# A change to a kernel

A Trainium2 kernel in raw Bass. Each change is traced through the code before it is run; then its result is given, and at the end why.

## The inputs

From the reference program:

~~~python
kernel_name = 'mk_conv_seq_d1_conv_nchw64_949f32'
~~~

The reference program's inputs, by name, type and shape:

~~~text
x: float32 [8, 64, 161, 400]
L0_conv_log_dt: float32 [161]
L0_conv_log_A_real: float32 [161, 32]
L0_conv_A_imag: float32 [161, 32]
L0_conv_C_re: float32 [161, 32]
L0_conv_C_im: float32 [161, 32]
L0_conv_Dskip: float32 [161]
L0_conv_Wout: float32 [322, 161]
L0_conv_bout: float32 [322]
L0_conv_w0: float32 [1, 64, 161, 1]
L0_conv_b0: float32 [1, 64, 161, 1]
L0_conv_w1: float32 [1, 64, 161, 1]
L0_conv_b1: float32 [1, 64, 161, 1]
L0_conv_Wg: float32 [64, 64, 1, 1]
L0_conv_bg: float32 [64]
L0_conv_Wi: float32 [64, 64, 1, 1]
L0_conv_bi: float32 [64]
L0_conv_Wc: float32 [64, 64, 3, 1]
L0_conv_bc: float32 [64]
~~~

## The kernel

This version passes the check below. Parts that the changes do not touch are left out, as marked.

~~~python
from contextlib import ExitStack
import concourse.bass as bass
from concourse import mybir
F32 = mybir.dt.float32
F32R = mybir.dt.float32r
BF16 = mybir.dt.bfloat16
ACT = mybir.ActivationFunctionType
ALU = mybir.AluOpType
AX = mybir.AxisListType
P = 128
B, C, F, T = 8, 64, 161, 400
NS = 32
PAIRS = (F + 1) // 2
GP = 4
NG = -(-PAIRS // GP)
PER_B = T // P
TAIL = T - PER_B * P
NCHUNK = B * PER_B
XSLOTS = 7
XUNITS = [(0, 2), (2, 2), (4, 3)]
OSLOTS = 3
H0 = 128
HR = F - H0
KR = 3 * HR + 2
LG = 4
NLG = C // LG
NSUB = C // 2
O2 = 2 * F
NTOT = C * F
SPLITS = [(0, 0), (0, 1), (0, 2), (1, 0), (1, 1), (2, 0)]
NSP = len(SPLITS)
K_MEAN, K_STD, K_ONE = 0, NSP, 2 * NSP
WIN = P - 32
LN1, LN2 = 10, 5
LN = LN1 + LN2
EARLY = 6
VSLOTS = 4
SLAG = 3
LEAD = 2
TWO_PI = 6.283185307179586
assert TAIL * B == P and NG % XSLOTS == 0 and NG % OSLOTS == 0
def pairs_of(g):
    return min(GP, PAIRS - g * GP)
def freqs_of(g):
    return min(2 * GP, F - g * 2 * GP)
def conv_seq_program(nc, x, log_dt, log_A_real, A_imag, C_re, C_im, Dskip, Wout, bout, w0, b0, w1, b1,
                     Wg, bg, Wi, bi, Wc, bc, out):
    ctx = ExitStack()
    with ctx:
        def sb(name, shape, dt=F32):
            return ctx.enter_context(nc.sbuf_tensor(name, shape, dt))
        def sem(name):
            return ctx.enter_context(nc.semaphore(name))
# ... lines 54 to 58 left out
        parts = sb("parts", [P, 8, GP * P], F32R)
        def groups_in(at, n):
            return parts[:, at:at + n, :].rearrange("p s (i t) -> p s i t", i=GP)
        zh, zl = groups_in(0, 2), groups_in(2, 2)
        zrT = groups_in(4, 2)
        vh, vl = groups_in(0, VSLOTS), groups_in(VSLOTS, VSLOTS)
        OEND = OSLOTS * GP * P
        turn = sb("turn", [P, OEND + 12 * F // 2 + 2 * LG * KR])
        def piece(at, pattern, **sizes):
            n = 1
            for v in sizes.values():
                n *= v
            return turn[:, at:at + n].rearrange(pattern, **sizes)
        zr = piece(OEND + 4 * F, "p (s c k) -> p s c k", s=2, c=LG, k=KR)
        sig = piece(OEND, "p (s c f) -> p s c f", s=2, c=2, f=F)
        glu = [piece(at, "p (c f) -> p c f", c=2, f=F)
               for at in (OEND + 2 * LG * KR + 4 * F, 0)]
        x1c = piece(0, "p (s n t) -> p s n t", s=2, n=GP, t=P)
        gate = piece(2 * GP * P, "p (s w) -> p s w", s=2, w=GP * P)
        oring = piece(0, "p (s n t) -> p s n t", s=OSLOTS, n=GP, t=P)
        vw = piece(OEND, "p (s n t) -> p s n t", s=2, n=GP, t=P)
# ... lines 80 to 87 left out
        half = sb("half", [P, 1])
        Lsrc = sb("Lsrc", [P, 224], BF16)
        Lt = sb("Lt", [P, 4, P], BF16)
        G = sb("G", [P, PAIRS, P])
        Wib = sb("Wib", [P, P])
        Wh = sb("Wh", [P, O2], F32R)
        Wl = sb("Wl", [P, O2], F32R)
        Wr = sb("Wr", [KR, O2], F32R)
        Wself_h, Wself_l = sb("Wself_h", [P, P], F32R), sb("Wself_l", [P, P], F32R)
        Wprev_h, Wprev_l = sb("Wprev_h", [P, P], F32R), sb("Wprev_l", [P, P], F32R)
        Rg = sb("Rg", [P, (NG // 4) * GP * P + P * pairs_of(NG - 1)], BF16)
        Rw = sb("Rw", [P, GP * P], BF16)
        w1c = sb("w1c", [P, PAIRS])
# ... lines 101 to 103 left out
        ps = ctx.enter_context(nc.psum_tensor("ps", [P, 8, 512], F32))
        zf = z[:, :, :].rearrange("p a b -> p (a b)")
        xf = x1[:, :, :].rearrange("p a b -> p (a b)")
        used = {"x": 0, "z": 0}
        def scratch(where, a, b=None):
            n = a * (b or 1)
            at = used[where]
            used[where] += n
            assert used[where] <= C * F
            piece = (xf if where == "x" else zf)[:, at:at + n]
            return piece.rearrange("p (a b) -> p a b", a=a) if b else piece
# ... lines 115 to 124 left out
        w0c, b0c, b1c = (scratch("x", PAIRS) for _ in range(3))
        WgL, WiL, WgT = scratch("x", P), scratch("x", P), scratch("x", C)
        WcL, WcT = scratch("x", 6 * C), scratch("x", 3, C)
        WoL, WoR, boL, bc2 = scratch("x", 3, F), scratch("x", 3, KR), scratch("x", 3), scratch("x", 1)
        Gb = scratch("z", GP, P)
        mA, mB, mI = scratch("z", P + WIN), scratch("z", P + WIN), scratch("z", P)
        one1 = scratch("z", 2)
        Wself, Wprev = scratch("x", P), scratch("x", P)
        bg1, bi1 = scratch("x", C), scratch("x", C)
        bgrow, birow = scratch("x", 2 * GP, C), scratch("x", 2 * GP, C)
# ... lines 135 to 138 left out
        kdram = nc.dram_tensor("kdram", [F, C * C], F32, kind="Internal").ap()
        xtail = nc.dram_tensor("xtail", [C * F, P], F32, kind="Internal").ap()
# ... lines 141 to 143 left out
        s_kd = sem("s_kd")
# ... lines 145 to 152 left out
        s_rows = sem("s_rows")
        s_wT = sem("s_wT")
        s_gb = sem("s_gb")
        s_gbu = sem("s_gbu")
        s_rg = sem("s_rg")
        s_rgev = sem("s_rgev")
        s_ob = sem("s_ob")
# ... lines 160 to 180 left out
        s_LT = sem("s_LT")
        s_Lt = sem("s_Lt")
        s_x1T = sem("s_x1T")
        s_x1c = sem("s_x1c")
        s_gw = sem("s_gw")
        s_gate = sem("s_gate")
        s_v = sem("s_v")
# ... lines 188 to 195 left out
        s_oev = sem("s_oev")
        s_st = [sem(f"s_st{i}") for i in range(OSLOTS)]
        OEV = 1
        def conv_bank(g):
            return g % 2 if g in (2, 3) else 2 + g % 2
        block = ctx.enter_context(nc.Block())
        def unit_of(g):
            return [u for u, (slot, n) in enumerate(XUNITS) if slot <= g % XSLOTS < slot + n][0]
        def x_landed(j, g):
            return j * (32 * (NG // XSLOTS)) + 32 * (g // XSLOTS + 1)
        def out_halves(g):
            q0, n = g * GP, pairs_of(g)
            return [(max(q0, 1), n - (q0 == 0)), (q0, n)]
        def stored(j, groups, slot, tail):
            a_chunk = 32 * (NG // OSLOTS)
            mine = [sum(n for _, n in out_halves(i)) if tail else 2 for i in range(slot, NG, OSLOTS)]
            return j * a_chunk + OEV + 16 * sum(mine[:groups])
        @block.sync
        def _(sp):
            def halves(dst, src):
                sp.dma_start(dst[:, 0, :], src[0:P, :]).then_inc(s_par, 16)
                sp.dma_start(dst[0:HR, 1, :], src[P:F, :]).then_inc(s_par, 16)
            sp.wait_ge(s_zero, 1)
            for dst, src in ((lAr, log_A_real), (Aim, A_imag), (Cr, C_re), (Ci, C_im)):
                halves(dst, src)
            for dst, src in ((ldt, log_dt), (dsk, Dskip)):
                col = src.rearrange("(h a) -> h a", a=1)
                sp.dma_start(dst[:, 0:1], col[0:P, :]).then_inc(s_par, 16)
                sp.dma_start(dst[0:HR, 1:2], col[P:F, :]).then_inc(s_par, 16)
            for dst, src in ((WgL, Wg), (WiL, Wi)):
                for h in range(2):
# ... lines 227 to 242 left out
            def load_x(src, start, row, u, r, j):
                slot, n = XUNITS[u]
                g = r * XSLOTS + slot
                nf = sum(freqs_of(g + i) for i in range(n))
                sp.wait_ge(s_xt, NG * j + g + n)
                dst = xring[:, slot:slot + n, :, :].rearrange("p s m t -> p (s m) t")
                for h in range(2):
                    m = (nf + 1 - h) // 2
                    part = bass.AP(src.tensor, start + (2 * GP * g + h) * row, [[F * row, C], [2 * row, m], [1, P]])
                    sp.dma_start(dst[64 * h:64 * h + 64, 0:m, :], part).then_inc(s_x[u], 16)
# ... lines 253 to 274 left out
            for s in range(OSLOTS):
                sp.wait_ge(s_st[s], stored(NCHUNK, NG // OSLOTS, s, True))
        @block.gpsimd
        def _(pool):
            done = [0]
            def step(ins):
                done[0] += 1
                ins.then_inc(s_pset, 1)
                pool.wait_ge(s_pset, done[0])
            step(pool.memset(ident[:, :], 0.0))
            step(pool.affine_select(out=ident[:, :], in_=ident[:, :], compare_op=ALU.not_equal, fill=1.0,
                                    base=0, pattern=[[-1, P]], channel_multiplier=1))
            step(pool.tensor_copy(identb[:, :], ident[:, :]))
            step(pool.memset(half[:, :], 0.5))
            pool.wait_ge(s_ready, 1)
            def chunk(j):
                def low(i):
                    pool.wait_ge(s_zhi, NLG * j + i + 1)
                    pool.tensor_tensor(zr[:, (i + 1) % 2, :, HR:2 * HR], z[:, LG * i:LG * i + LG, H0:F],
                                       zr[:, (i + 1) % 2, :, 0:HR], ALU.subtract).then_inc(s_zr, 1)
                def add(s):
                    pool.wait_ge(s_glu, NSUB * j + s + 1)
                    dst = x1[:, 0:F, 2 * s:2 * s + 2]
                    pool.tensor_tensor(dst, dst, glu[s % 2].rearrange("p c f -> p f c"),
                                       ALU.add).then_inc(s_add, 1)
                low(0)
                low(1)
                for i in range(NLG):
                    if i + 2 < NLG:
                        low(i + 2)
                    add(2 * i)
                    add(2 * i + 1)
                for at in (0, LN1):
                    pool.wait_ge(s_ln, LN * j + at + 2)
                    pool.tensor_tensor(std[:, :], var_n[:, :], half[:, :], ALU.pow).then_inc(s_std, 1)
                for g in range(NG):
                    n = pairs_of(g)
                    pool.wait_ge(s_vh, NG * j + g + 1)
                    pool.tensor_tensor(vl[:, g % VSLOTS, 0:n, :], vw[:, g % 2, 0:n, :],
                                       vh[:, g % VSLOTS, 0:n, :].bitcast(F32), ALU.subtract).then_inc(s_vl, 1)
            with pool.Fori(0, NCHUNK + 1) as j:
                chunk(j)
        @block.scalar
        def _(act):
# ... lines 319 to 326 left out
            def gelu(j, g):
                nf = freqs_of(g)
                act.wait_ge(s_conv, NG * j + g + 1)
                act.activation(z[:, :, 2 * GP * g:2 * GP * g + nf],
                               ps[:, conv_bank(g), 0:C * nf].rearrange("p (h l) -> p l h", h=nf),
                               ACT.Gelu).then_inc(s_gelu, 1)
            def x_tokens(j, g):
                nf = freqs_of(g)
                act.wait_ge(s_xt, NG * j + g + 1 + XSLOTS)
                act.activation(xf[:, 2 * GP * C * g:2 * GP * C * g + C * nf], ps[:, 6 + g % 2, 0:C * nf],
                               ACT.Copy).then_inc(s_xtev, 1)
            def store(b, k, g):
                j = NCHUNK if b is None else b * PER_B + k
                act.wait_ge(s_oev, NG * j + g + 1 + OEV)
                for h, (q, n) in enumerate(out_halves(g)):
                    src = oring[64 * h:64 * h + 64, g % OSLOTS, q - GP * g:q - GP * g + n, :]
                    f0 = 2 * q - 1 + h
                    if b is not None:
                        dst = bass.AP(out.tensor, b * (C * F * T) + k * P + f0 * T, [[F * T, C], [2 * T, n], [1, P]])
                        act.dma_start(dst, src).then_inc(s_st[g % OSLOTS], 16)
                        continue
                    for i in range(n):
                        dst = bass.AP(out.tensor, (f0 + 2 * i) * T + PER_B * P,
                                      [[F * T, C], [C * F * T, B], [1, TAIL]])
                        act.dma_start(dst, src[:, i, :].rearrange("c (b t) -> c b t", b=B))\
                           .then_inc(s_st[g % OSLOTS], 16)
            def mixing(j, still=None):
                def sigmoid(s):
                    act.wait_ge(s_y, NSUB * j + s + 1)
                    if s >= 2:
                        act.wait_ge(s_glu, NSUB * j + s - 1)
                    bank = 6 - 2 * (s % 2)
                    act.activation(sig[:, s % 2, :, :], ps[:, bank:bank + 2, F:O2], ACT.Sigmoid).then_inc(s_sig, 1)
                def last_parts(i):
                    if i >= 2:
                        act.wait_ge(s_rT, NLG * j + i - 1)
                    src = z[:, LG * i:LG * i + LG, H0:F]
                    if i == 0:
                        act.wait_ge(s_gelu, NG * j + NG)
                    act.activation(zr[:, (i + 1) % 2, :, 0:HR].bitcast(F32R), src, ACT.Copy)
                    act.activation(zr[:, (i + 1) % 2, :, 2 * HR:3 * HR], src, ACT.Copy).then_inc(s_zhi, 1)
                last_parts(0)
                act.wait_ge(s_vl, NG * j + OEV)
                last_parts(1)
                for i in range(NLG + 1):
                    if i < NLG:
                        act.wait_ge(s_zT, NLG * j + i + 1)
                        if i >= 2:
                            act.wait_ge(s_y, NSUB * j + 2 * i - 2)
                        act.activation(zh[:, i % 2, :, :], ps[:, 2 + i % 2, :].rearrange("p (l t) -> p l t", l=LG),
                                       ACT.Copy).then_inc(s_zh, 1)
                        act.wait_ge(s_rT, NLG * j + i + 1)
                        act.activation(zrT[0:KR, i % 2, :, :],
                                       ps[0:KR, i % 2, :].rearrange("p (l t) -> p l t", l=LG),
                                       ACT.Copy).then_inc(s_zrT, 1)
                        if i + 2 < NLG:
                            last_parts(i + 2)
                    if still and i < SLAG:
                        store(*still, NG - SLAG + i)
                    if i >= 1:
                        sigmoid(2 * i - 2)
                        sigmoid(2 * i - 1)
            def gating(j):
                def x1_copy(g):
                    n = pairs_of(g)
                    act.wait_ge(s_x1T, NG * j + g + 1)
                    if g >= 2:
                        act.wait_ge(s_gw, NG * j + g - 1)
                    act.activation(x1c[:, g % 2, 0:n, :], ps[:, g % 2, 0:P * n].rearrange("p (n t) -> p n t", n=n),
                                   ACT.Copy).then_inc(s_x1c, 1)
                def gate_of(q):
                    w = C * freqs_of(q)
                    act.wait_ge(s_gw, NG * j + q + 1)
                    if q >= 2:
                        act.wait_ge(s_v, NG * j + q - 1)
                    act.activation(gate[:, q % 2, 0:w], ps[:, 4 + q % 2, 0:w], ACT.Sigmoid,
                                   scale=rstd[:, 0:1]).then_inc(s_gate, 1)
                for s in range(OSLOTS):
                    act.wait_ge(s_st[s], stored(j, 0, s, False))
                x1_copy(0)
                x1_copy(1)
                for g in range(2, NG + 2):
                    if g < NG:
                        x1_copy(g)
                    gate_of(g - 2)
            def last_phase(b, k):
                j = NCHUNK if b is None else b * PER_B + k
                early = EARLY if b is not None else 0
                def high(g):
                    n = pairs_of(g)
                    act.wait_ge(s_vw, NG * j + g + 1)
                    if g >= VSLOTS:
                        act.wait_ge(s_o, NG * j + g - VSLOTS + 2)
                    act.activation(vh[:, g % VSLOTS, 0:n, :], vw[:, g % 2, 0:n, :], ACT.Copy).then_inc(s_vh, 1)
                for g in range(early):
                    gelu(j + 1, g)
                for g in range(NG):
                    high(g)
                    if early and g >= 1:
                        x_tokens(j + 1, g - 1)
                    if early <= g + LEAD - 1 < NG and early:
                        gelu(j + 1, g + LEAD - 1)
                    if g >= SLAG:
                        store(b, k, g - SLAG)
                if early:
                    x_tokens(j + 1, NG - 1)
                if b is None:
                    for g in range(NG - SLAG, NG):
                        store(b, k, g)
# ... lines 436 to 448 left out
        def _(pe):
# ... lines 450 to 461 left out
                pe.matmul(ps[:, 4, 2 * i:2 * i + 2], pmask[0:1, i, :], one1[0:1, :], start=True, stop=True)
            pe.matmul(ps[:, 5, :], mI[0:1, :], birow[0:1, :, :].rearrange("p a b -> p (a b)"), start=True,
                      stop=True).then_inc(s_wT, 1)
            for s in range(-(-NG // 4)):
                groups = range(4 * s, min(4 * s + 4, NG))
                if s >= 2:
                    pe.wait_ge(s_rgev, s - 1)
                for g in groups:
                    n = pairs_of(g)
                    o = ps[:, 6 + s % 2, 0:P * n]
                    at = WIN - 32 * (g % 4)
                    pe.wait_ge(s_gb, g + 1)
                    pe.matmul(o, mA[:, at:at + P], G[:, GP * g:GP * g + n, :].rearrange("p a b -> p (a b)"),
                              start=(g == groups[0]), stop=False, skip_group_check=True)
                    pe.matmul(o, mB[0:1, at:at + P], bgrow[0:1, 0:2 * n, :].rearrange("p a b -> p (a b)"),
                              start=False, stop=False, skip_group_check=True)
                    pe.matmul(o, mB[:, at:at + P], Gb[:, 0:n, :].rearrange("p a b -> p (a b)"),
                              start=False, stop=(g == groups[-1]), skip_group_check=True).then_inc(s_gbu, 1)
            pe.matmul(ps[:, 0, 0:PAIRS], Wself[:, :], b1c, start=True, stop=False, skip_group_check=True)
            pe.matmul(ps[:, 0, 1:PAIRS], Wprev[:, :], b1c[:, 0:PAIRS - 1], start=False, stop=True,
                      skip_group_check=True).then_inc(s_ob, 1)
            pe.wait_ge(s_ready, 1)
            def s4d(j, g):
                pe.wait_ge(s_t, 2 * NG * j + 2 * g + 2)
                pe.wait_ge(s_x[unit_of(g)], x_landed(j, g))
                if g >= 4:
                    pe.wait_ge(s_gelu, NG * j + (g - 1 if g >= 6 else g - 3))
                for i in range(pairs_of(g)):
                    ins = pe.matmul(ps[:, conv_bank(g), P * i:P * i + P], xring[:, g % XSLOTS, i, :],
                                    tring[:, g % 3, i, :], start=True, stop=True)
                ins.then_inc(s_conv, 1)
            def x_tokens(j, g):
                if g >= 2:
                    pe.wait_ge(s_xtev, NG * j + g - 1)
                for i in range(pairs_of(g)):
                    ins = pe.transpose(ps[:, 6 + g % 2, P * i:P * i + P], xring[:, g % XSLOTS, i, :], ident[:, :])
                ins.then_inc(s_xt, 1)
            def chunk(j, tail):
                pe.wait_ge(s_gelu, NG * j + NG)
                for i in range(NLG + 1):
                    if i < NLG:
# ... lines 503 to 512 left out
                        for c in range(LG):
                            ins = pe.transpose(ps[0:KR, i % 2, P * c:P * c + P], zr[:, (i + 1) % 2, c, :],
                                               ident[:, :])
                        ins.then_inc(s_rT, 1)
                    if i >= 1:
                        k = (i - 1) % 2
                        pe.wait_ge(s_zl, NLG * j + i)
                        for s in (2 * i - 2, 2 * i - 1):
# ... lines 521 to 524 left out
                            if s >= 2:
                                pe.wait_ge(s_glu, NSUB * j + s - 1)
                            for c in range(2):
                                o = ps[:, 6 - 2 * (s % 2) + c, 0:O2]
# ... lines 529 to 534 left out
                                ins = pe.matmul(o, zrT[0:KR, k, l, :], Wr[:, :], start=False, stop=True)
                            ins.then_inc(s_y, 1)
                early = EARLY if not tail else 0
                for g in range(min(early, 2)):
                    s4d(j + 1, g)
                pe.wait_ge(s_add, NSUB * j + NSUB)
                def x1_channels(g):
                    if g >= 2:
                        pe.wait_ge(s_x1c, NG * j + g - 1)
                    for i in range(pairs_of(g)):
                        f = 2 * (GP * g + i)
                        ins = pe.transpose(ps[:, g % 2, P * i:P * i + P], xf[:, C * f:C * f + P], ident[:, :])
                    ins.then_inc(s_x1T, 1)
                def gate_products(k):
                    pe.wait_ge(s_x1c, NG * j + k + 1)
                    if k == 0:
                        pe.wait_ge(s_glu, NSUB * j + NSUB)
                    if k >= 2:
                        pe.wait_ge(s_v, NG * j + k - 1)
                    for i in range(pairs_of(k)):
                        pe.matmul(ps[:, 4 + k % 2, P * i:P * i + P], x1c[:, k % 2, i, :], G[:, GP * k + i, :],
                                  start=(i == 0), stop=False, skip_group_check=True)
                        pe.matmul(ps[:, 6 + k % 2, P * i:P * i + P], x1c[:, k % 2, i, :], Wib[:, :],
                                  start=(i == 0), stop=False, skip_group_check=True)
                def rank_one(k):
                    w = P * pairs_of(k)
                    pe.matmul(ps[:, 4 + k % 2, 0:w], Lt[:, k % 4, :], Rg[:, GP * P * (k // 4):GP * P * (k // 4) + w],
                              start=False, stop=True, skip_group_check=True)
                    pe.matmul(ps[:, 6 + k % 2, 0:w], Lt[:, 0, :], Rw[:, 0:w],
                              start=False, stop=True, skip_group_check=True).then_inc(s_gw, 1)
                x1_channels(0)
                x1_channels(1)
                gate_products(0)
                gate_products(1)
                pe.wait_ge(s_ln, LN * j + LN1)
                for q in range(4):
                    at = WIN - 32 * q
                    ins = pe.transpose(ps[:, 0, 0:256].bitcast(BF16)[:, P * q:P * q + P],
                                       Lsrc[:, at:at + P], identb[:, :])
                ins.then_inc(s_LT, 1)
                pe.wait_ge(s_Lt, j + 1)
                rank_one(0)
# ... lines 577 to 583 left out
                def v_channels(g):
                    pe.wait_ge(s_n, NG * j + g + 1)
                    if g >= 2:
                        pe.wait_ge(s_vw, NG * j + g - 1)
                    for i in range(pairs_of(g)):
                        f = 2 * (GP * g + i)
                        ins = pe.transpose(ps[:, g % 2, P * i:P * i + P], xf[:, C * f:C * f + P], ident[:, :])
                    ins.then_inc(s_vT, 1)
                def conv(k):
                    n = pairs_of(k)
# ... lines 594 to 606 left out
                    for m, (cols, w, v) in enumerate(work):
                        ins = pe.matmul(cols, w[:, :], v.rearrange("p n t -> p (n t)"), start=(m == 0),
                                        stop=(m == len(work) - 1), skip_group_check=True)
                    ins.then_inc(s_o, 1)
                if early:
                    pe.wait_ge(s_x1c, NG * j + NG)
                for g in range(2, early - 1):
                    s4d(j + 1, g)
                if early:
# ... lines 616 to 636 left out
        def _(dve):
            done = [0]
            def step(ins):
                done[0] += 1
                ins.then_inc(s_set, 1)
                dve.wait_ge(s_set, done[0])
            def tt(o, a, b, op):
                step(dve.tensor_tensor(o, a, b, op))
            def ts(o, a, s1, s2, op0, op1=ALU.bypass):
                step(dve.tensor_scalar(o, a, s1, s2, op0, op1) if s2 is not None
                     else dve.tensor_scalar(o, a, s1, None, op0))
            def stt(o, a, s, b, op0, op1):
                step(dve.scalar_tensor_tensor(out=o, in0=a, scalar=s, in1=b, op0=op0, op1=op1))
            add, sub, mul = ALU.add, ALU.subtract, ALU.mult
            dve.memset(xf, 0.0).then_inc(s_zero, 1)
            step(dve.memset(zf, 0.0))
            step(dve.memset(tring[:, :, :, :], 0.0))
            step(dve.memset(G[:, :, :], 0.0))
            step(dve.memset(toep[64:P, PAIRS - 1, :], 0.0))
            for m in (Wib, Lsrc, w1c):
                step(dve.memset(m[:, :], 0.0))
            step(dve.memset(Lsrc[:, WIN + K_ONE:WIN + K_ONE + 3], 1.0))
            step(dve.memset(mA[:, WIN + K_MEAN:WIN + K_MEAN + NSP], -1.0))
            step(dve.memset(mB[:, WIN + K_STD:WIN + K_STD + NSP], 1.0))
            step(dve.memset(mI[:, K_ONE:K_ONE + 3], 1.0))
            step(dve.memset(one1, 1.0))
            dve.memset(ms[:, :], 0.0).then_inc(s_xt, XSLOTS)
# ... lines 664 to 773 left out
            tt(Wl[:, :], ps[:, 2, 0:O2], Wh[:, :].bitcast(F32), sub)
            step(dve.tensor_copy(Wr[:, :], ps[0:KR, 3, 0:O2]))
            step(dve.tensor_copy(pm, ps[:, 4, 0:6:2]))
            for h in range(2):
                r = slice(C * h, C * h + C)
                tt(G[r, :, r], WgT[r, :].unsqueeze(1).to_broadcast([C, PAIRS, C]),
                   w0c[r, :].unsqueeze(2).to_broadcast([C, PAIRS, C]), mul)
            def split(bank, w, dst):
                src = ps[:, bank, 0:w]
                step(dve.tensor_copy(hb[0][:, 0:w], src))
                tt(sa[:, 0:w], src, hb[0][:, 0:w], sub)
                step(dve.tensor_copy(hb[1][:, 0:w], sa[:, 0:w]))
                tt(sb_[:, 0:w], sa[:, 0:w], hb[1][:, 0:w], sub)
                step(dve.tensor_copy(hb[2][:, 0:w], sb_[:, 0:w]))
                ts(sa[:, 0:w], hb[0][:, 0:w], pm[:, 0:1], None, mul)
                stt(sc[:, 0:w], hb[1][:, 0:w], pm[:, 1:2], sa[:, 0:w], mul, add)
                return dve.scalar_tensor_tensor(out=dst, in0=hb[2][:, 0:w], scalar=pm[:, 2:3], in1=sc[:, 0:w],
                                                op0=mul, op1=add)
            step(split(5, P * GP, Rw[:, :]))
            for g in range(NG):
                n = pairs_of(g)
                if g >= 1:
                    dve.wait_ge(s_gbu, g)
                for h in range(2):
                    r = slice(C * h, C * h + C)
                    ins = dve.tensor_tensor(Gb[r, 0:n, r], WgT[r, :].unsqueeze(1).to_broadcast([C, n, C]),
                                            b0c[r, GP * g:GP * g + n].unsqueeze(2).to_broadcast([C, n, C]), mul)
                    if h == 0:
                        step(ins)
                ins.then_inc(s_gb, 1)
                if g % 4 == 3 or g == NG - 1:
                    w = P * (GP if g % 4 == 3 else n)
                    dve.wait_ge(s_gbu, g + 1)
                    split(6 + (g // 4) % 2, w, Rg[:, GP * P * (g // 4):GP * P * (g // 4) + w]).then_inc(s_rgev, 1)
                    dve.wait_ge(s_rgev, g // 4 + 1)
            dve.wait_ge(s_ob, 1)
            ts(obias[:, :], ps[:, 0, 0:PAIRS], bc2, None, add)
            step(dve.memset(zr[:, 1, :, 3 * HR:KR], 1.0))
            dve.memset(xf[:, C * F:], 0.0).then_inc(s_ready, 1)
            dve.wait_ge(s_ready, 1)
            dve.wait_ge(s_toep, 32)
            def toeplitz(j, g):
                n = pairs_of(g)
                if g >= 3:
                    dve.wait_ge(s_conv, NG * j + g - 2)
                for h in range(2):
                    dve.tensor_copy(tring[64 * h:64 * h + 64, g % 3, 0:n, 64 * h:64 * h + 64],
                                    toep[64 * h:64 * h + 64, GP * g:GP * g + n, :]).then_inc(s_t, 1)
            def chunk(j, tail):
                early = EARLY if not tail else 0
                def bn1(s):
                    dve.wait_ge(s_add, NSUB * j + s + 1)
                    dve.bn_stats(stats[:, s, :], x1[:, 0:F, 2 * s:2 * s + 2]).then_inc(s_bn1, 1)
                for i in range(NLG + 1):
                    if i < NLG:
                        dve.wait_ge(s_zh, NLG * j + i + 1)
                        if i >= 2:
                            dve.wait_ge(s_y, NSUB * j + 2 * i - 2)
                        dve.tensor_tensor(zl[:, i % 2, :, :], ps[:, 2 + i % 2, :].rearrange("p (l t) -> p l t", l=LG),
                                          zh[:, i % 2, :, :].bitcast(F32), sub).then_inc(s_zl, 1)
                    if i == 1:
                        dve.wait_ge(s_st[0], stored(j, 0, 0, False))
                    if 4 <= i < 4 + min(early, 3):
                        toeplitz(j + 1, i - 4)
                    if i >= 1:
                        for s in (2 * i - 2, 2 * i - 1):
                            dve.wait_ge(s_sig, NSUB * j + s + 1)
                            if s >= 2:
                                dve.wait_ge(s_add, NSUB * j + s - 1)
                            bank = 6 - 2 * (s % 2)
                            dve.tensor_tensor(glu[s % 2], ps[:, bank:bank + 2, 0:F], sig[:, s % 2, :, :],
# ... lines 845 to 849 left out
                at = [LN * j]
                def ln_step(ins):
                    at[0] = at[0] + 1
                    ins.then_inc(s_ln, 1)
                    dve.wait_ge(s_ln, at[0])
                def std_of(nstats, roots, meanwhile=None):
                    ln_step(dve.bn_aggr(mv[:, :], stats[:, 0:nstats, :]))
                    ln_step(dve.tensor_scalar(var_n[:, :], mv[:, 1:2], float(NTOT) / (NTOT - 1), None, mul))
                    if meanwhile:
                        meanwhile()
                    dve.wait_ge(s_std, roots)
                    ln_step(dve.tensor_scalar(ms[:, 1:2], std[:, :], 1e-8, None, add))
                    ln_step(dve.reciprocal(rstd[:, :], ms[:, 1:2]))
                dve.wait_ge(s_ready, 1)
                dve.wait_ge(s_bn1, NSUB * j + NSUB)
                std_of(NSUB, 2 * j + 1)
                ln_step(dve.tensor_copy(ms[:, 0:1], mv[:, 0:1]))
                fac = Lsrc[:, WIN:WIN + 2 * NSP].rearrange("p (m k) -> p m k", m=2)
                rest = ms[:, :]
# ... lines 869 to 878 left out
                def bn2(g):
                    dve.wait_ge(s_v, NG * j + g + 1)
                    v = xf[:, 2 * GP * C * g:2 * GP * C * g + C * freqs_of(g)]
                    dve.bn_stats(stats[:, g, :], v).then_inc(s_bn2, 1)
                for g in range(NG):
                    if early and g in (1, 2):
                        toeplitz(j + 1, g + 2)
                    w = C * freqs_of(g)
                    dve.wait_ge(s_gate, NG * j + g + 1)
                    dve.tensor_tensor(xf[:, 2 * GP * C * g:2 * GP * C * g + w], ps[:, 6 + g % 2, 0:w],
                                      gate[:, g % 2, 0:w], mul).then_inc(s_v, 1)
                    if g >= 1:
                        bn2(g - 1)
                bn2(NG - 1)
# ... lines 893 to 896 left out
                def norm(g):
                    v = xf[:, 2 * GP * C * g:2 * GP * C * g + C * freqs_of(g)]
                    dve.tensor_scalar(v, v, rstd[:, 0:1], nmr[:, 0:1], mul, add).then_inc(s_n, 1)
# ... lines 900 to 932 left out
_NAMES = ["log_dt", "log_A_real", "A_imag", "C_re", "C_im", "Dskip", "Wout", "bout", "w0", "b0", "w1", "b1",
          "Wg", "bg", "Wi", "bi", "Wc", "bc"]
def kernel(**inputs):
# ... lines 936 to 941 left out
    for name in ["x"] + ["L0_conv_" + n for n in _NAMES]:
        a = _np.ascontiguousarray(inputs[name])
        arrays[f"in_{name}_dram"] = a
        args.append(nc.dram_tensor(f"in_{name}_dram", a.shape, _mybir.dt.from_np(a.dtype),
                                   kind="ExternalInput").ap())
    out = nc.dram_tensor("out_dram", (B, C, F, T), F32, kind="ExternalOutput").ap()
# ... lines 948 to 951 left out
~~~

## The check

Each version is built for the chip and then run in the instruction-level simulator with its race detector on. The run must end, and the outputs must be finite and agree with the reference within bounds. A version can fail by a data race, a semaphore race, a deadlock, NaN or inf, wrong values, a read of memory that it has not written, or a refusal by the build. The simulator fills memory that was never written with NaN and refuses most reads of bytes that still belong to an earlier tile. The race detector takes semaphore waits and drains, with what follows from them, as order. Queue order serves between TensorE's matmuls and transposes, except in the row-tile case below; on another engine it does not order a compute instruction's write after an earlier compute instruction's read, whatever the distance. It also counts as data races, when nothing orders them, two engines on one PSUM bank and 32-partition quadrant, reads included; two matmuls from different row tiles of one tiling mode into one bank and quadrant; and two Pool instructions in which different Q7 cores both read or both write the same 16 partitions, the cores being counted from each operand's start partition. A wait on an engine's compute instruction covers its earlier compute instructions. Most reads of SBUF or PSUM bytes last written under another tensor's name are refused, padding included.

## Change 1, to the kernel above

~~~diff
--- before.py
+++ after.py
@@ -18,6 +18,7 @@
 NCHUNK = B * PER_B
 XSLOTS = 7
 XUNITS = [(0, 2), (2, 2), (4, 3)]
+GSLOTS = 3
 OSLOTS = 3
 H0 = 128
 HR = F - H0
@@ -61,6 +62,7 @@
             return parts[:, at:at + n, :].rearrange("p s (i t) -> p s i t", i=GP)
         zh, zl = groups_in(0, 2), groups_in(2, 2)
         zrT = groups_in(4, 2)
+        x1h, x1l = groups_in(0, 2), groups_in(2, 2)
         vh, vl = groups_in(0, VSLOTS), groups_in(VSLOTS, VSLOTS)
         OEND = OSLOTS * GP * P
         turn = sb("turn", [P, OEND + 12 * F // 2 + 2 * LG * KR])
@@ -73,7 +75,6 @@
         sig = piece(OEND, "p (s c f) -> p s c f", s=2, c=2, f=F)
         glu = [piece(at, "p (c f) -> p c f", c=2, f=F)
                for at in (OEND + 2 * LG * KR + 4 * F, 0)]
-        x1c = piece(0, "p (s n t) -> p s n t", s=2, n=GP, t=P)
         gate = piece(2 * GP * P, "p (s w) -> p s w", s=2, w=GP * P)
         oring = piece(0, "p (s n t) -> p s n t", s=OSLOTS, n=GP, t=P)
         vw = piece(OEND, "p (s n t) -> p s n t", s=2, n=GP, t=P)
@@ -88,8 +89,9 @@
         half = sb("half", [P, 1])
         Lsrc = sb("Lsrc", [P, 224], BF16)
         Lt = sb("Lt", [P, 4, P], BF16)
-        G = sb("G", [P, PAIRS, P])
-        Wib = sb("Wib", [P, P])
+        G = sb("G", [P, PAIRS, C])
+        gates = sb("gates", [P, 2 * GSLOTS * GP + 2, P], F32R)
+        GH, GL, WIH, WIL = 0, GSLOTS * GP, 2 * GSLOTS * GP, 2 * GSLOTS * GP + 1
         Wh = sb("Wh", [P, O2], F32R)
         Wl = sb("Wl", [P, O2], F32R)
         Wr = sb("Wr", [KR, O2], F32R)
@@ -126,7 +128,8 @@
         WgL, WiL, WgT = scratch("x", P), scratch("x", P), scratch("x", C)
         WcL, WcT = scratch("x", 6 * C), scratch("x", 3, C)
         WoL, WoR, boL, bc2 = scratch("x", 3, F), scratch("x", 3, KR), scratch("x", 3), scratch("x", 1)
-        Gb = scratch("z", GP, P)
+        Gb = zf[:, 0:PAIRS * C].rearrange("p (a b) -> p a b", a=PAIRS)
+        Wib = scratch("z", P)
         mA, mB, mI = scratch("z", P + WIN), scratch("z", P + WIN), scratch("z", P)
         one1 = scratch("z", 2)
         Wself, Wprev = scratch("x", P), scratch("x", P)
@@ -153,7 +156,6 @@
         s_rows = sem("s_rows")
         s_wT = sem("s_wT")
         s_gb = sem("s_gb")
-        s_gbu = sem("s_gbu")
         s_rg = sem("s_rg")
         s_rgev = sem("s_rgev")
         s_ob = sem("s_ob")
@@ -181,7 +183,10 @@
         s_LT = sem("s_LT")
         s_Lt = sem("s_Lt")
         s_x1T = sem("s_x1T")
-        s_x1c = sem("s_x1c")
+        s_x1h = sem("s_x1h")
+        s_x1l = sem("s_x1l")
+        s_gh = sem("s_gh")
+        s_gl = sem("s_gl")
         s_gw = sem("s_gw")
         s_gate = sem("s_gate")
         s_v = sem("s_v")
@@ -196,6 +201,12 @@
         s_oev = sem("s_oev")
         s_st = [sem(f"s_st{i}") for i in range(OSLOTS)]
         OEV = 1
+        def gate_bank(g, m):
+            w = min(P, C * freqs_of(g))
+            banks = ps[:, 4 + 2 * (g % 2):6 + 2 * (g % 2), :].rearrange("p b (i m c) -> p (b i) m c", i=2, m=2)
+            return banks[:, 0:pairs_of(g), m, 0:w]
+        def by_pair(a, g):
+            return a.rearrange("p (n w) -> p n w", n=pairs_of(g))
         def conv_bank(g):
             return g % 2 if g in (2, 3) else 2 + g % 2
         block = ctx.enter_context(nc.Block())
@@ -297,14 +308,29 @@
                     dst = x1[:, 0:F, 2 * s:2 * s + 2]
                     pool.tensor_tensor(dst, dst, glu[s % 2].rearrange("p c f -> p f c"),
                                        ALU.add).then_inc(s_add, 1)
+                def gate_low(g):
+                    at, n = GP * (g % GSLOTS), pairs_of(g)
+                    for h in range(2):
+                        r = slice(C * h, C * h + C)
+                        pool.wait_ge(s_gh, 2 * NG * j + 2 * g + h + 1)
+                        if g or h:
+                            pool.wait_ge(s_gl, 2 * NG * j + 2 * g + h)
+                        pool.tensor_tensor(gates[r, GL + at:GL + at + n, r], G[r, GP * g:GP * g + n, :],
+                                           gates[r, GH + at:GH + at + n, r].bitcast(F32),
+                                           ALU.subtract).then_inc(s_gl, 1)
                 low(0)
                 low(1)
                 for i in range(NLG):
+                    if 8 <= i < 8 + GSLOTS:
+                        gate_low(i - 8)
                     if i + 2 < NLG:
                         low(i + 2)
                     add(2 * i)
                     add(2 * i + 1)
                 for at in (0, LN1):
+                    if at:
+                        for g in range(GSLOTS, NG):
+                            gate_low(g)
                     pool.wait_ge(s_ln, LN * j + at + 2)
                     pool.tensor_tensor(std[:, :], var_n[:, :], half[:, :], ALU.pow).then_inc(s_std, 1)
                 for g in range(NG):
@@ -350,6 +376,11 @@
                                       [[F * T, C], [C * F * T, B], [1, TAIL]])
                         act.dma_start(dst, src[:, i, :].rearrange("c (b t) -> c b t", b=B))\
                            .then_inc(s_st[g % OSLOTS], 16)
+            def gate_high(j, g):
+                at, n = GH + GP * (g % GSLOTS), pairs_of(g)
+                for h in range(2):
+                    r = slice(C * h, C * h + C)
+                    act.activation(gates[r, at:at + n, r], G[r, GP * g:GP * g + n, :], ACT.Copy).then_inc(s_gh, 1)
             def mixing(j, still=None):
                 def sigmoid(s):
                     act.wait_ge(s_y, NSUB * j + s + 1)
@@ -381,34 +412,38 @@
                                        ACT.Copy).then_inc(s_zrT, 1)
                         if i + 2 < NLG:
                             last_parts(i + 2)
+                    if 6 <= i < 6 + GSLOTS:
+                        gate_high(j, i - 6)
                     if still and i < SLAG:
                         store(*still, NG - SLAG + i)
                     if i >= 1:
                         sigmoid(2 * i - 2)
                         sigmoid(2 * i - 1)
             def gating(j):
-                def x1_copy(g):
+                def x1_high(g):
                     n = pairs_of(g)
                     act.wait_ge(s_x1T, NG * j + g + 1)
                     if g >= 2:
                         act.wait_ge(s_gw, NG * j + g - 1)
-                    act.activation(x1c[:, g % 2, 0:n, :], ps[:, g % 2, 0:P * n].rearrange("p (n t) -> p n t", n=n),
-                                   ACT.Copy).then_inc(s_x1c, 1)
+                    act.activation(x1h[:, g % 2, 0:n, :], ps[:, g % 2, 0:P * n].rearrange("p (n t) -> p n t", n=n),
+                                   ACT.Copy).then_inc(s_x1h, 1)
                 def gate_of(q):
                     w = C * freqs_of(q)
                     act.wait_ge(s_gw, NG * j + q + 1)
                     if q >= 2:
                         act.wait_ge(s_v, NG * j + q - 1)
-                    act.activation(gate[:, q % 2, 0:w], ps[:, 4 + q % 2, 0:w], ACT.Sigmoid,
+                    act.activation(by_pair(gate[:, q % 2, 0:w], q), gate_bank(q, 0), ACT.Sigmoid,
                                    scale=rstd[:, 0:1]).then_inc(s_gate, 1)
                 for s in range(OSLOTS):
                     act.wait_ge(s_st[s], stored(j, 0, s, False))
-                x1_copy(0)
-                x1_copy(1)
+                x1_high(0)
+                x1_high(1)
                 for g in range(2, NG + 2):
                     if g < NG:
-                        x1_copy(g)
+                        x1_high(g)
                     gate_of(g - 2)
+                    if g - 2 + GSLOTS < NG:
+                        gate_high(j, g - 2 + GSLOTS)
             def last_phase(b, k):
                 j = NCHUNK if b is None else b * PER_B + k
                 early = EARLY if b is not None else 0
@@ -462,6 +497,7 @@
                 pe.matmul(ps[:, 4, 2 * i:2 * i + 2], pmask[0:1, i, :], one1[0:1, :], start=True, stop=True)
             pe.matmul(ps[:, 5, :], mI[0:1, :], birow[0:1, :, :].rearrange("p a b -> p (a b)"), start=True,
                       stop=True).then_inc(s_wT, 1)
+            pe.wait_ge(s_gb, 2)
             for s in range(-(-NG // 4)):
                 groups = range(4 * s, min(4 * s + 4, NG))
                 if s >= 2:
@@ -470,13 +506,16 @@
                     n = pairs_of(g)
                     o = ps[:, 6 + s % 2, 0:P * n]
                     at = WIN - 32 * (g % 4)
-                    pe.wait_ge(s_gb, g + 1)
-                    pe.matmul(o, mA[:, at:at + P], G[:, GP * g:GP * g + n, :].rearrange("p a b -> p (a b)"),
+                    pe.matmul(o, mB[0:1, at:at + P], bgrow[0:1, 0:2 * n, :].rearrange("p a b -> p (a b)"),
                               start=(g == groups[0]), stop=False, skip_group_check=True)
-                    pe.matmul(o, mB[0:1, at:at + P], bgrow[0:1, 0:2 * n, :].rearrange("p a b -> p (a b)"),
-                              start=False, stop=False, skip_group_check=True)
-                    pe.matmul(o, mB[:, at:at + P], Gb[:, 0:n, :].rearrange("p a b -> p (a b)"),
-                              start=False, stop=(g == groups[-1]), skip_group_check=True).then_inc(s_gbu, 1)
+                    for mask, factor in ((mA, G), (mB, Gb)):
+                        for h in range(2):
+                            r = slice(C * h, C * h + C)
+                            ins = pe.matmul(o.rearrange("p (n h c) -> p n h c", n=n, h=2)[:, :, h, :],
+                                            mask[r, at:at + P], factor[r, GP * g:GP * g + n, :],
+                                            start=False, stop=(g == groups[-1] and factor is Gb and h == 1),
+                                            skip_group_check=True)
+                ins.then_inc(s_rg, 1)
             pe.matmul(ps[:, 0, 0:PAIRS], Wself[:, :], b1c, start=True, stop=False, skip_group_check=True)
             pe.matmul(ps[:, 0, 1:PAIRS], Wprev[:, :], b1c[:, 0:PAIRS - 1], start=False, stop=True,
                       skip_group_check=True).then_inc(s_ob, 1)
@@ -540,28 +579,36 @@
                 pe.wait_ge(s_add, NSUB * j + NSUB)
                 def x1_channels(g):
                     if g >= 2:
-                        pe.wait_ge(s_x1c, NG * j + g - 1)
+                        pe.wait_ge(s_x1l, NG * j + g - 1)
                     for i in range(pairs_of(g)):
                         f = 2 * (GP * g + i)
                         ins = pe.transpose(ps[:, g % 2, P * i:P * i + P], xf[:, C * f:C * f + P], ident[:, :])
                     ins.then_inc(s_x1T, 1)
                 def gate_products(k):
-                    pe.wait_ge(s_x1c, NG * j + k + 1)
+                    pe.wait_ge(s_x1l, NG * j + k + 1)
+                    pe.wait_ge(s_gl, 2 * NG * j + 2 * k + 2)
                     if k == 0:
                         pe.wait_ge(s_glu, NSUB * j + NSUB)
                     if k >= 2:
                         pe.wait_ge(s_v, NG * j + k - 1)
                     for i in range(pairs_of(k)):
-                        pe.matmul(ps[:, 4 + k % 2, P * i:P * i + P], x1c[:, k % 2, i, :], G[:, GP * k + i, :],
-                                  start=(i == 0), stop=False, skip_group_check=True)
-                        pe.matmul(ps[:, 6 + k % 2, P * i:P * i + P], x1c[:, k % 2, i, :], Wib[:, :],
-                                  start=(i == 0), stop=False, skip_group_check=True)
+                        o = ps[:, 4 + 2 * (k % 2) + i // 2, 2 * P * (i % 2):2 * P * (i % 2) + 2 * P]
+                        at = GP * (k % GSLOTS) + i
+                        high = gates[:, GH + at:WIH + 1:WIH - GH - at, :]
+                        low = gates[:, GL + at:WIL + 1:WIL - GL - at, :]
+                        pe.matmul(o, x1h[:, k % 2, i, :], high, start=(i % 2 == 0), stop=False, skip_group_check=True)
+                        pe.matmul(o, x1h[:, k % 2, i, :], low, start=False, stop=False, skip_group_check=True)
+                        pe.matmul(o, x1l[:, k % 2, i, :], high, start=False, stop=False, skip_group_check=True)
                 def rank_one(k):
-                    w = P * pairs_of(k)
-                    pe.matmul(ps[:, 4 + k % 2, 0:w], Lt[:, k % 4, :], Rg[:, GP * P * (k // 4):GP * P * (k // 4) + w],
-                              start=False, stop=True, skip_group_check=True)
-                    pe.matmul(ps[:, 6 + k % 2, 0:w], Lt[:, 0, :], Rw[:, 0:w],
-                              start=False, stop=True, skip_group_check=True).then_inc(s_gw, 1)
+                    for i in range(0, pairs_of(k), 2):
+                        n = min(2, pairs_of(k) - i)
+                        o = ps[:, 4 + 2 * (k % 2) + i // 2, :].rearrange("p (i m c) -> p i m c", i=2, m=2)
+                        at = GP * P * (k // 4) + P * i
+                        pe.matmul(o[:, 0:n, 0, :], Lt[:, k % 4, :], Rg[:, at:at + P * n],
+                                  start=False, stop=False, skip_group_check=True)
+                        ins = pe.matmul(o[:, 0:n, 1, :], Lt[:, 0, :], Rw[:, 0:P * n],
+                                        start=False, stop=True, skip_group_check=True)
+                    ins.then_inc(s_gw, 1)
                 x1_channels(0)
                 x1_channels(1)
                 gate_products(0)
@@ -609,7 +656,7 @@
                                         stop=(m == len(work) - 1), skip_group_check=True)
                     ins.then_inc(s_o, 1)
                 if early:
-                    pe.wait_ge(s_x1c, NG * j + NG)
+                    pe.wait_ge(s_x1l, NG * j + NG)
                 for g in range(2, early - 1):
                     s4d(j + 1, g)
                 if early:
@@ -651,9 +698,9 @@
             dve.memset(xf, 0.0).then_inc(s_zero, 1)
             step(dve.memset(zf, 0.0))
             step(dve.memset(tring[:, :, :, :], 0.0))
-            step(dve.memset(G[:, :, :], 0.0))
+            step(dve.tensor_copy(gates[:, 0:WIH, :].rearrange("p a b -> p (a b)"), zf[:, 0:WIH * P]))
             step(dve.memset(toep[64:P, PAIRS - 1, :], 0.0))
-            for m in (Wib, Lsrc, w1c):
+            for m in (Lsrc, w1c):
                 step(dve.memset(m[:, :], 0.0))
             step(dve.memset(Lsrc[:, WIN + K_ONE:WIN + K_ONE + 3], 1.0))
             step(dve.memset(mA[:, WIN + K_MEAN:WIN + K_MEAN + NSP], -1.0))
@@ -774,10 +821,12 @@
             tt(Wl[:, :], ps[:, 2, 0:O2], Wh[:, :].bitcast(F32), sub)
             step(dve.tensor_copy(Wr[:, :], ps[0:KR, 3, 0:O2]))
             step(dve.tensor_copy(pm, ps[:, 4, 0:6:2]))
-            for h in range(2):
-                r = slice(C * h, C * h + C)
-                tt(G[r, :, r], WgT[r, :].unsqueeze(1).to_broadcast([C, PAIRS, C]),
-                   w0c[r, :].unsqueeze(2).to_broadcast([C, PAIRS, C]), mul)
+            step(dve.tensor_copy(gates[:, WIH, :], Wib))
+            tt(gates[:, WIL, :], Wib, gates[:, WIH, :].bitcast(F32), sub)
+            dve.wait_ge(s_kd, 32)
+            for dst, w in ((G[:, :, :], w0c), (Gb, b0c)):
+                dve.tensor_tensor(dst, WgT.unsqueeze(1).to_broadcast([P, PAIRS, C]),
+                                  w.unsqueeze(2).to_broadcast([P, PAIRS, C]), mul).then_inc(s_gb, 1)
             def split(bank, w, dst):
                 src = ps[:, bank, 0:w]
                 step(dve.tensor_copy(hb[0][:, 0:w], src))
@@ -790,22 +839,11 @@
                 return dve.scalar_tensor_tensor(out=dst, in0=hb[2][:, 0:w], scalar=pm[:, 2:3], in1=sc[:, 0:w],
                                                 op0=mul, op1=add)
             step(split(5, P * GP, Rw[:, :]))
-            for g in range(NG):
-                n = pairs_of(g)
-                if g >= 1:
-                    dve.wait_ge(s_gbu, g)
-                for h in range(2):
-                    r = slice(C * h, C * h + C)
-                    ins = dve.tensor_tensor(Gb[r, 0:n, r], WgT[r, :].unsqueeze(1).to_broadcast([C, n, C]),
-                                            b0c[r, GP * g:GP * g + n].unsqueeze(2).to_broadcast([C, n, C]), mul)
-                    if h == 0:
-                        step(ins)
-                ins.then_inc(s_gb, 1)
-                if g % 4 == 3 or g == NG - 1:
-                    w = P * (GP if g % 4 == 3 else n)
-                    dve.wait_ge(s_gbu, g + 1)
-                    split(6 + (g // 4) % 2, w, Rg[:, GP * P * (g // 4):GP * P * (g // 4) + w]).then_inc(s_rgev, 1)
-                    dve.wait_ge(s_rgev, g // 4 + 1)
+            for k in range(-(-NG // 4)):
+                w = P * GP if 4 * k + 3 < NG else P * pairs_of(NG - 1)
+                dve.wait_ge(s_rg, k + 1)
+                split(6 + k % 2, w, Rg[:, GP * P * k:GP * P * k + w]).then_inc(s_rgev, 1)
+                dve.wait_ge(s_rgev, k + 1)
             dve.wait_ge(s_ob, 1)
             ts(obias[:, :], ps[:, 0, 0:PAIRS], bc2, None, add)
             step(dve.memset(zr[:, 1, :, 3 * HR:KR], 1.0))
@@ -852,6 +890,11 @@
                     at[0] = at[0] + 1
                     ins.then_inc(s_ln, 1)
                     dve.wait_ge(s_ln, at[0])
+                def x1_low(g):
+                    n = pairs_of(g)
+                    dve.wait_ge(s_x1h, NG * j + g + 1)
+                    dve.tensor_tensor(x1l[:, g % 2, 0:n, :], ps[:, g % 2, 0:P * n].rearrange("p (n t) -> p n t", n=n),
+                                      x1h[:, g % 2, 0:n, :].bitcast(F32), sub).then_inc(s_x1l, 1)
                 def std_of(nstats, roots, meanwhile=None):
                     ln_step(dve.bn_aggr(mv[:, :], stats[:, 0:nstats, :]))
                     ln_step(dve.tensor_scalar(var_n[:, :], mv[:, 1:2], float(NTOT) / (NTOT - 1), None, mul))
@@ -862,7 +905,7 @@
                     ln_step(dve.reciprocal(rstd[:, :], ms[:, 1:2]))
                 dve.wait_ge(s_ready, 1)
                 dve.wait_ge(s_bn1, NSUB * j + NSUB)
-                std_of(NSUB, 2 * j + 1)
+                std_of(NSUB, 2 * j + 1, lambda: (x1_low(0), x1_low(1)))
                 ln_step(dve.tensor_copy(ms[:, 0:1], mv[:, 0:1]))
                 fac = Lsrc[:, WIN:WIN + 2 * NSP].rearrange("p (m k) -> p m k", m=2)
                 rest = ms[:, :]
@@ -883,10 +926,12 @@
                 for g in range(NG):
                     if early and g in (1, 2):
                         toeplitz(j + 1, g + 2)
+                    if g + 2 < NG:
+                        x1_low(g + 2)
                     w = C * freqs_of(g)
                     dve.wait_ge(s_gate, NG * j + g + 1)
-                    dve.tensor_tensor(xf[:, 2 * GP * C * g:2 * GP * C * g + w], ps[:, 6 + g % 2, 0:w],
-                                      gate[:, g % 2, 0:w], mul).then_inc(s_v, 1)
+                    dve.tensor_tensor(by_pair(xf[:, 2 * GP * C * g:2 * GP * C * g + w], g), gate_bank(g, 1),
+                                      by_pair(gate[:, g % 2, 0:w], g), mul).then_inc(s_v, 1)
                     if g >= 1:
                         bn2(g - 1)
                 bn2(NG - 1)
~~~

### Trace

1. The hunks, in order.
- `GSLOTS = 3` is added.
- `x1h`, `x1l` alias `parts` slots 0-1 and 2-3, as `zh`, `zl` do; `x1c` goes.
- `G` shrinks to `[P, PAIRS, C]`; new `gates`, `[P, 26, P]` F32R.
- `Gb` becomes `zf[:, 0:PAIRS * C]`; `Wib` moves to z scratch.
- `s_gbu`, `s_x1c` go; `s_x1h`, `s_x1l`, `s_gh`, `s_gl` come.
- `gate_bank`, `by_pair`: banks 4-5 for even g, 6-7 for odd g.
- Pool `gate_low`; ScalarE `gate_high`, `x1_high`, new views in `gate_of`.
- TensorE setup: one wait on `s_gb`, four 64-row matmuls per group into bank `6 + s % 2`, `s_rg`.
- `gate_products`, `rank_one`: new bank layout; F32R operands in `gate_products`.
- VectorE setup: zero copy into `gates`, `WIH`/`WIL`, wait on `s_kd`, `G` and `Gb` products, a new `split` loop.
- VectorE `x1_low` and the new product views.

2. Constants. PAIRS = 81, NG = 21, NLG = 16, WIN = 96. `pairs_of(20)` = 1, `freqs_of(20)` = 1. GH = 0, GL = 12, WIH = 24, WIL = 25.

3. Space. `G` falls from 81·128·4 = 41472 to 20736 bytes per partition. `gates` adds 26·512 = 13312 and the 512 bytes of `Wib` leave. The net is 7936 bytes less. In z scratch `Gb` (512 elements) is replaced by `Wib` (128), so the `used` assert eases.

4. Does `Gb` overlap live scratch? It covers `zf` elements 0 to 5183. The z scratch taken before `Wib` is in lines 115 to 124, which are left out. The place of `mA`, `mB`, `mI`, `one1` against 5184 therefore cannot be formed. The new `dve.wait_ge(s_kd, 32)` precedes the write; its increments are also left out. The verdict does not rest on this. The zero copy reads `zf[:, 0:3072]` after `step(dve.memset(zf, 0.0))`, which is waited on.

5. The TensorE setup, trip s = 0, g = 0: n = 4, `o = ps[:, 6, 0:512]`, at = 96. After `pe.wait_ge(s_gb, 2)` TensorE issues:
- M0: `mB[0:1, 96:224]` × `bgrow[0:1]`, start true, operands from partition 0.
- M1: `mA[0:64, 96:224]` × `G[0:64, 0:4, :]`, into columns h = 0 of each pair.
- M2: `mA[64:128, 96:224]` × `G[64:128, 0:4, :]`, into columns h = 1.
- M3, M4: the same with `mB` and `Gb`.
The stationary operand has 128 columns, so each matmul writes all 128 partitions of bank 6, four quadrants.

6. Which row tiles are these? The Trainium skill, "TensorE: Matmul & The Clock Gate", states that the row of the tile position follows the partition where `lhsT` and `rhs` start. M1 and M3 have 64 rows from partition 0; M2 and M4 have 64 rows from partition 64. They are two row tiles of one 64-row tiling mode. Before the change the matmuls were `mA[:, ...]` and `mB[:, ...]` over 128 rows plus `mB[0:1, ...]`, all starting at partition 0.

7. Is anything ordering M1 and M2? The inner loops `for mask, factor` and `for h in range(2)` hold no wait and no drain. The only increment is `ins.then_inc(s_rg, 1)`, once per s, after all groups, and only VectorE waits on it. The removed `pe.wait_ge(s_gb, g + 1)` sat between groups; it is gone too. `pe.wait_ge(s_rgev, s - 1)` applies only at s ≥ 2 and ahead of a whole trip. The Trainium skill, "PSUM — Partial Sum Buffer", states that different row tiles cannot access one bank at the same time, that software must synchronise them, and that such writes into one bank and quadrant raise a collision. It also treats collisions by bank and quadrant, not by address, so the disjoint columns of h = 0 and h = 1 give no separation. The check grants queue order between TensorE instructions except across row tiles. M1 and M2 in bank 6 are an unordered pair on every schedule. The same recurs for each of the 21 groups, down to g = 20 in bank 7 at s = 5.

8. Would the build refuse these operands first? Start partitions 0 and 64 match between `mask[r]` and `factor[r]`. The output starts at PSUM partition 0 and stays within one bank, 256 columns strided. `G[:, :, :]` and `Gb` are written from `WgT` and `w0c`/`b0c`, all from partition 0. F32R writers are ScalarE Copy, VectorE copy and subtract, and Pool subtract, the same writer types as `vh`, `Wh`, `zl`, `vl`. The slice `gates[:, GH + at:WIH + 1:WIH - GH - at, :]` at at = 0 gives rows 0, 24; at at = 11 gives 11, 24. `low` at at = 0 gives 12, 25. Steps stay under 3200 elements, and the moving size is 256. Whether a fp32 64-row matmul or a strided F32R moving operand has a further build rule, the Trainium skill does not say.

9. Accumulation bits in setup. At s = 0, M0 with start clears bank 6 and writes all 512 columns; later matmuls add. At s = 5 the only group is g = 20, with 128 columns, and w = 128 matches. `s_rg` reaches k + 1 once per trip, six trips, and `split` waits for it.

10. `gates` slot reuse. `gate_high(j, 3)` writes GH slot 0 after `gate_of(0)`, which waits `s_gw >= NG*j + 1`. That follows `gate_products(0)`, which waited `s_gl >= 2*NG*j + 2`, so both the TensorE and Pool reads are covered. `gate_low(3)` waits `s_gh >= 42j + 7` and inherits that order. In the next chunk `gate_high(j+1, 0)` follows `gate_of(20)` and its wait on `s_gw`. Both `s_gh` and `s_gl` count 42 per chunk.

11. `x1h`, `x1l` and banks 0-1. `x1_low(g)` waits `s_x1h`, so VectorE reads the bank after ScalarE. `x1_channels(g)` waits `s_x1l >= g - 1`. `x1_high(g)` waits `s_gw >= g - 1`, covering the readers of slot g % 2. `gate_of(q)` precedes the VectorE product through `s_gate`, and `gate_products(k)` waits `s_v >= k - 1` before it reuses the banks.

12. Deadlock? Pool runs the first `pow` before `gate_low(3..20)`, and VectorE waits for the second root only after its g loop. `x1_low(2)` needs `x1_high(2)`, which needs `s_gw >= 1` from `rank_one(0)` and `s_x1T >= 3`. The TensorE loop order is in lines 577 to 583, left out.

13. Weighing. The pair M1, M2 of step 7 lies in setup, before any chunk, and is certain on every schedule from the printed lines. The `Gb` overlap of step 4 is only possible and undecided. A build refusal would come earlier, but no printed operand was found to break a stated rule. The forecast is a data race: two row tiles writing PSUM bank 6 in the same quadrants with no wait between them.

Verdict before the run: it fails with a data race (chance of passing: 7 in 100).

### Result

The version failed with a data race.

~~~text
PsumBankConflict: PSUM bank conflict (core 0): PE WRITE(ps) and the earlier PE WRITE(ps) both use PSUM bank 6, partitions 0-31, and nothing orders them: the earlier instruction is PE instruction #17 and engine PE is only synchronized with PE instructions through #15. PSUM collision: two Tensor Engine matmuls from different row tiles (stationary operands at SBUF partitions 0 and 64, tiling mode 64x128) write the same PSUM bank quadrant (partitions 0-127 and 0-127) without ordering. The PE array runs different row tiles of one tiling mode concurrently; on trn2 this is NRT error 1004 (PSUM_COLLISION) at 4 or more fp32 columns per matmul and silently wrong sums at 1-2 columns.
Prior Instruction I-2534 :  PE Matmult out=[dt.float32@ps_set+3072:[[4096, 128], [128, 4], [1, 64]]] in=[dt.float32@G_set:[[5184, 64], [1, 256]], dt.float32@z_set+8416:[[10304, 64], [1, 128]]] start_tensor_calc=False stop_tensor_calc=False tile_size=(64, 128) tile_position=(0, 0) 
Current Instruction I-2535 :  PE Matmult out=[dt.float32@ps_set+3136:[[4096, 128], [128, 4], [1, 64]]] in=[dt.float32@G_set+331776:[[5184, 64], [1, 256]], dt.float32@z_set+667872:[[10304, 64], [1, 128]]] start_tensor_calc=False stop_tensor_calc=False tile_size=(64, 128) tile_position=(64, 0) 
~~~

## Trying a fix

Step 7 found it: instructions #17 and I-2535 are its M1 and M2, bank 6, stationary partitions 0 and 64. A wait or an explicit drain can separate the halves; grouping by half needs one per trip. `gate_low`'s second half likewise lacks a wait before `low`'s differently numbered Q7 cores; mended too.

~~~diff
--- before.py
+++ after.py
@@ -157,4 +157,5 @@
         s_wT = sem("s_wT")
         s_gb = sem("s_gb")
+        s_gbu = sem("s_gbu")
         s_rg = sem("s_rg")
         s_rgev = sem("s_rgev")
@@ -314,9 +315,8 @@
                         r = slice(C * h, C * h + C)
                         pool.wait_ge(s_gh, 2 * NG * j + 2 * g + h + 1)
-                        if g or h:
-                            pool.wait_ge(s_gl, 2 * NG * j + 2 * g + h)
                         pool.tensor_tensor(gates[r, GL + at:GL + at + n, r], G[r, GP * g:GP * g + n, :],
                                            gates[r, GH + at:GH + at + n, r].bitcast(F32),
                                            ALU.subtract).then_inc(s_gl, 1)
+                        pool.wait_ge(s_gl, 2 * NG * j + 2 * g + h + 1)
                 low(0)
                 low(1)
@@ -503,13 +503,17 @@
                 if s >= 2:
                     pe.wait_ge(s_rgev, s - 1)
-                for g in groups:
-                    n = pairs_of(g)
-                    o = ps[:, 6 + s % 2, 0:P * n]
-                    at = WIN - 32 * (g % 4)
-                    pe.matmul(o, mB[0:1, at:at + P], bgrow[0:1, 0:2 * n, :].rearrange("p a b -> p (a b)"),
-                              start=(g == groups[0]), stop=False, skip_group_check=True)
-                    for mask, factor in ((mA, G), (mB, Gb)):
-                        for h in range(2):
-                            r = slice(C * h, C * h + C)
+                for h in range(2):
+                    r = slice(C * h, C * h + C)
+                    if h == 1:
+                        ins.then_inc(s_gbu, 1)
+                        pe.wait_ge(s_gbu, s + 1)
+                    for g in groups:
+                        n = pairs_of(g)
+                        o = ps[:, 6 + s % 2, 0:P * n]
+                        at = WIN - 32 * (g % 4)
+                        if h == 0:
+                            pe.matmul(o, mB[0:1, at:at + P], bgrow[0:1, 0:2 * n, :].rearrange("p a b -> p (a b)"),
+                                      start=(g == groups[0]), stop=False, skip_group_check=True)
+                        for mask, factor in ((mA, G), (mB, Gb)):
                             ins = pe.matmul(o.rearrange("p (n h c) -> p n h c", n=n, h=2)[:, :, h, :],
                                             mask[r, at:at + P], factor[r, GP * g:GP * g + n, :],
~~~

Each trip finishes its matmuls from partition 0 before those from partition 64 start. `s_gbu` rises once per trip, matching `s + 1`; bank reuse two trips later already waits on `s_rgev`. `s_rg` keeps its count, and only the first matmul clears bits. Pool now waits on each half it has just issued. One more semaphore is taken. The left-out scratch lines under `Gb` remain the main risk of a second fault. Chance of passing: 77 in 100.

The patched version passed the check.

The run confirms that one wait on `s_gbu` between the halves removes the reported pair; it was not run on a chip. The patch cures the fault and keeps the compact `G` and the 64-row halves. It gives up the overlap of the two row tiles within a trip and, on Pool, any overlap of `gate_low`'s second half with the next `low`. No run tested the Pool hunk alone; its need follows from the check's rule on Q7 cores, since no wait in change 1 orders `gate_low`'s second half before the next `low`.

## Why change 1 failed

The page that step 7 cites, "PSUM — Partial Sum Buffer", decides the case: matmuls from different row tiles of one tiling mode must not write one bank and quadrant unsynchronised, and disjoint columns do not help. Before the change these lines were protected because all their operands started at partition 0.

A chip would meet the fault too: that page gives error 1004 at 4 or more columns per matmul, and these write 256, or 64 for the last group (not run).

The trace in hindsight. Step 7 decided the case, on step 6's row tiles.

Step 4's doubt is partly settled. `z_set+8416` less at = 96 puts `mA` at 8320 and so `Wib` at 8192; these and the later z scratch lie beyond the 5184 elements of `Gb`. The patched version keeps the `Gb` line, and the check reports nothing there. Step 8's doubt is settled too: the build accepted the operands.

Step 12 rested on left-out lines: "waits for the second root only after its g loop" is not printed, nor is TensorE's loop order. Step 4 also stopped at left-out lines, and said so. Step 10 followed `gate_low` against the other engines, but not against the Pool instruction after it.

To carry over. When a change splits a matmul's contraction into partition slices such as `[0:64]` and `[64:128]`, list each matmul's operand start partition and its output bank and quadrants. Two row tiles of one tiling mode writing one bank and quadrant need a wait or a drain between them, even at disjoint columns.
